# A change to a kernel

A Trainium2 kernel in raw Bass. Each change is traced through the code before it is run; then its result is given, and at the end why.

## The inputs

From the reference program:

~~~python
kernel_name = 'mk_adj_resnorm_d2_adj_r2_2f5a1f'
_drawn_inputs = setup_inputs
def setup_inputs(seed: int=0):
    np.random.seed(seed)
    _w = jnp.asarray
    def _rec_inputs():
        import jax
        import jax.numpy as jnp
        _gk = jax.random.key(seed)
        x = -9.806e-05 + 1 * jax.random.normal(jax.random.fold_in(_gk, 1), (4096, 64), jnp.float32)
        _a = jax.random.bernoulli(jax.random.fold_in(_gk, 2), 0.000488281, (4096, 4096))
        _a = jnp.logical_or(_a, jnp.swapaxes(_a, -1, -2))
        _a = jnp.logical_or(_a, jnp.eye(4096, dtype=bool))
        adj = _a.astype(jnp.int32)
        return (x, adj)
    x, adj = _rec_inputs()
    def _L0_gnn_setup():
        import jax, jax.numpy as jnp
        import numpy as np
        N = 4096
        D = 64
        NEG_INF = -9000000000000000.0
        LEAKY_SLOPE = 0.01
        key = jax.random.key(seed)
        k1, k2, k3 = jax.random.split(key, 3)
        h = jax.random.normal(k1, (N, D), dtype=jnp.float32)
        adj = jax.random.randint(k2, (N, N), 0, 2, dtype=jnp.int32)
        bound = float(np.sqrt(6.0 / (2 * D + 1)))
        a = jax.random.uniform(k3, (2 * D, 1), dtype=jnp.float32, minval=-bound, maxval=bound)
        return {'h': h, 'adj': adj, 'a': a}
    _L0_gnn_all = _L0_gnn_setup()
    _L0_gnn_in = {k: v for k, v in _L0_gnn_all.items() if k in ('a',)}
    del _L0_gnn_all
    def _L1_gnn_setup():
        import jax, jax.numpy as jnp
        import numpy as np
        ALPHA = 0.2
        NEG_INF = -9000000000000000.0
        key = jax.random.key(seed)
        k1, k2, k3, k4 = jax.random.split(key, 4)
        N, F_IN, F_OUT = (512, 64, 64)
        h = jax.random.normal(k1, (N, F_IN), dtype=jnp.float32)
        adj = jax.random.randint(k2, (N, N), 0, 2, dtype=jnp.int32)
        lim_W = 1.414 * np.sqrt(6.0 / (F_IN + F_OUT))
        W = jax.random.uniform(k3, (F_IN, F_OUT), minval=-lim_W, maxval=lim_W, dtype=jnp.float32)
        lim_a = 1.414 * np.sqrt(6.0 / (2 * F_OUT + 1))
        a = jax.random.uniform(k4, (2 * F_OUT, 1), minval=-lim_a, maxval=lim_a, dtype=jnp.float32)
        return {'h': h, 'adj': adj, 'W': W, 'a': a}
    _L1_gnn_all = _L1_gnn_setup()
    _L1_gnn_in = {k: v for k, v in _L1_gnn_all.items() if k in ('W', 'a')}
    del _L1_gnn_all
    return {'x': x, 'adj': adj, 'L0_gnn_a': _L0_gnn_in['a'], 'L1_gnn_W': _L1_gnn_in['W'], 'L1_gnn_a': _L1_gnn_in['a']}
def setup_inputs(seed=0):
    import zlib
    import numpy as np
    out = dict(_drawn_inputs(seed))
    spreads = {}
    factors = {}
    for name, (base, spread) in spreads.items():
        noise = np.random.default_rng([zlib.crc32(name.encode()), seed]).standard_normal(out[name].shape)
        drawn = base * np.exp(spread * noise) if base else spread * noise
        out[name] = jnp.asarray(drawn.astype(out[name].dtype))
    for name, factor in factors.items():
        out[name] = (out[name] * factor).astype(out[name].dtype)
    return out
~~~

## The kernel

This version passes the check below.

~~~python
from contextlib import ExitStack
import concourse.bass as bass
from concourse import mybir
P = 128
N = 4096
F = 64
NQ = 8
TI = 4
KB = 8
NB = 4
ROWS = TI * P
UNIT = TI * N // KB
VCOLS = 1664
FD = F + 1
SPLIT = 3
WC = SPLIT * FD
SR = 4
MR = 2
SLOPE = (0.01, 0.2)
EPS = 1e-5
NO_EDGE = 0x30
EPI = (13, 17)
EARLY = 6
WEIGH_V, WEIGH_A = 6, 4
ALU = mybir.AluOpType
ACT = mybir.ActivationFunctionType
AX = mybir.AxisListType
F32 = mybir.dt.float32
BF16 = mybir.dt.bfloat16
FP8 = mybir.dt.float8e4
I32 = mybir.dt.int32
U32 = mybir.dt.uint32
U16 = mybir.dt.uint16
U8 = mybir.dt.uint8
I8 = mybir.dt.int8
def fast_attention(nc, x, adj, a0, w1, a1, x1_dram, out):
    with ExitStack() as ctx:
        def sb(name, shape, dt):
            return ctx.enter_context(nc.sbuf_tensor(name, shape, dt))
        def ps(name, shape, dt):
            return ctx.enter_context(nc.psum_tensor(name, shape, dt))
        def sem(name):
            return ctx.enter_context(nc.semaphore(name))
        mask_t = sb("mask_t", [P, NQ, KB, TI, P], U32)
        adj_in = sb("adj_in", [P, 2, UNIT], I32)
        enc = sb("enc", [P, 2, UNIT // NB], F32)
        neg = sb("neg", [P, SR, ROWS, NB], I8)
        pos = sb("pos", [P, MR, ROWS, NB], I8)
        wmov = sb("wmov", [P, KB * NB, 2 * WC], BF16)
        val = sb("val", [P, KB * NB, FD], F32)
        prod = sb("prod", [P, 2, NB, FD], F32)
        xt = sb("xt", [F, ROWS], F32)
        scr = sb("scr", [P, 2, 2 * TI * FD], F32)
        resid = sb("resid", [P, TI, F], F32)
        xout = sb("xout", [P, TI, F], F32)
        ident = sb("ident", [P, P], F32)
        ones = sb("ones", [P, P], F32)
        att0 = sb("att0", [P, 2, F], F32)
        att1 = sb("att1", [F, 2], F32)
        wl1 = sb("wl1", [F, 2 * F], F32)
        proj = sb("proj", [F, F + 2], F32)
        dcol = sb("dcol", [P, 2, KB * NB], F32)
        scol = sb("scol", [P, 2, NQ, TI], F32)
        scur = sb("scur", [P, TI], F32)
        dcen = sb("dcen", [P, KB * NB], F32)
        scen = sb("scen", [P, 2, NQ * TI], F32)
        bcol = sb("bcol", [P, 2, KB * NB], F32)
        acol = sb("acol", [P, 2, 2, NQ, TI], F32)
        stat = sb("stat", [P, 2], F32)
        gst = sb("gst", [2, 4], F32)
        cmax = sb("cmax", [P, 2, 2], F32)
        meanv = sb("meanv", [P, F], F32)
        small = sb("small", [P, 6, TI], F32)
        bst = sb("bst", [P, TI, 6], F32)
        mv = sb("mv", [P, TI, 2], F32)
        def spare(q, half):
            flat = mask_t[:, q, :, :, :].rearrange("p k t i -> p (k t i)").bitcast(F32)
            return flat[:, half * NQ * TI * F:(half + 1) * NQ * TI * F].rearrange("p (t d) -> p t d", d=F)
        x_all, s_prod, d_prod = spare(NQ - 1, 0), spare(NQ - 1, 1), spare(NQ - 2, 0)
        acc = [ps(f"acc{t}", [P, 512], F32) for t in range(TI)]
        tb = ps("tb", [P, TI, P], F32)
        pg = ps("pg", [P, 512], F32)
        srcb = ps("srcb", [P, 2, 512], F32)
        x_landed = sem("x_landed")
        val_landed = sem("val_landed")
        w_landed = sem("w_landed")
        adj_landed = [sem(f"adj_landed{i}") for i in range(2)]
        res_landed = sem("res_landed")
        stored = sem("stored")
        ones_set = sem("ones_set")
        ident_zero = sem("ident_zero")
        ident_set = sem("ident_set")
        ones_col = sem("ones_col")
        wt_turned = sem("wt_turned")
        wt_copied = sem("wt_copied")
        wa_ready = sem("wa_ready")
        proj_set = sem("proj_set")
        s_mult = sem("s_mult")
        d_mult = sem("d_mult")
        s_set = sem("s_set")
        d_set = sem("d_set")
        enc_vec = sem("enc_vec")
        enc_pool = sem("enc_pool")
        turned = sem("turned")
        masked = sem("masked")
        rows_turned = sem("rows_turned")
        xt_set = sem("xt_set")
        projected = sem("projected")
        grp_set = sem("grp_set")
        scur_set = sem("scur_set")
        spread = sem("spread")
        stat_set = sem("stat_set")
        stat_turned = sem("stat_turned")
        gst_set = sem("gst_set")
        max_spread = sem("max_spread")
        cmax_set = sem("cmax_set")
        dcen_set = sem("dcen_set")
        b_set = sem("b_set")
        scen_set = sem("scen_set")
        a_set = sem("a_set")
        w_vec = sem("w_vec")
        w_act = sem("w_act")
        mean_sum = sem("mean_sum")
        mean_ps = sem("mean_ps")
        mean_set = sem("mean_set")
        signs = sem("signs")
        negs = sem("negs")
        poss = sem("poss")
        mm_done = sem("mm_done")
        acc_ready = sem("acc_ready")
        acc_free = sem("acc_free")
        pdone = [sem(f"pdone{i}") for i in range(2)]
        recips = sem("recips")
        bn_part = sem("bn_part")
        bn_done = sem("bn_done")
        elu_exp = sem("elu_exp")
        adj_v = adj.rearrange("(q t p) (k j) -> q k p t j", t=TI, p=P, k=KB)
        x_v = x.rearrange("(q t p) d -> q p t d", t=TI, p=P)
        x1_v = x1_dram.rearrange("(q t p) d -> q p t d", t=TI, p=P)
        out_v = out.rearrange("(q t p) d -> q p t d", t=TI, p=P)
        enc8 = enc[:, :, :].bitcast(U8)
        neg16 = neg[:, :, :, :].rearrange("p r i b -> p r (i b)").bitcast(U16)
        pos16 = pos[:, :, :, :].rearrange("p r i b -> p r (i b)").bitcast(U16)
        neg8 = neg[:, :, :, :].bitcast(FP8)
        pos8 = pos[:, :, :, :].bitcast(FP8)
        part = scr[:, 0, :].rearrange("p (t s c) -> p t s c", t=TI, s=2)
        num = scr[:, 1, 0:TI * FD].rearrange("p (t c) -> p t c", t=TI)
        tmp = scr[:, 1, TI * FD:2 * TI * FD].rearrange("p (t c) -> p t c", t=TI)
        zero_row, den, rden, var, rstd, mhalf = (small[:, i, :] for i in range(6))
        def wide(col, c):
            return col.unsqueeze(2).broadcast_to([P, TI, c])
        def later(count):
            return not isinstance(count, int) or count > 0
        def apart(eng, count):
            if not isinstance(count, int):
                eng.nop(nofuse=True)
        def is_first(q):
            return isinstance(q, int) and q == 0
        def is_last(q):
            return isinstance(q, int) and q == NQ - 1
        def all_supertiles(eng, body):
            for layer in range(2):
                body(layer, 0)
                with eng.Fori(1, NQ - 1) as q:
                    body(layer, q)
                body(layer, NQ - 1)
        def ahead(layer, q, k, steps):
            if layer == 1 or is_last(q) and k + steps >= KB:
                return None
            return q + (k + steps) // KB, (k + steps) % KB
        def before(layer, q):
            if is_first(q):
                return None if layer == 0 else (0, NQ - 1, NQ - 1)
            return layer, q - 1, NQ * layer + q - 1
        block = ctx.enter_context(nc.Block())
        @block.sync
        def _(sp):
            sp.dma_start(x_all, x.rearrange("(t p) d -> p t d", p=P)).then_inc(x_landed, 16)
            sp.dma_start(att0[:, :, :], a0.rearrange("(s d) o -> o s d", s=2).partition_broadcast(P)
                         .rearrange("p o s d -> p (o s) d")).then_inc(w_landed, 16)
            def load_adj(q, k):
                if later(KB * q + k - 1):
                    sp.wait_ge(enc_vec, KB * q + k - 1)
                    sp.wait_ge(enc_pool, KB * q + k - 1)
                sp.dma_start(adj_in[:, k % 2, :].rearrange("p (t j) -> p t j", t=TI), adj_v[q, k]).then_inc(adj_landed[k % 2], 16)
            load_adj(0, 0)
            for k in range(KB):
                sp.dma_start(val[:, NB * k:NB * (k + 1), 0:F], x.rearrange("(k p b) d -> k p b d", p=P, b=NB)[k])\
                    .then_inc(val_landed, 16)
            for half in range(2):
                sp.dma_start(att1[:, half:half + 1], a1[half * F:(half + 1) * F, :]).then_inc(w_landed, 16)
            sp.dma_start(wl1[:, 0:F], w1).then_inc(w_landed, 16)
            load_adj(0, 1)
            def store(q):
                sp.wait_ge(pdone[1], EPI[1] * (q + 1))
                sp.dma_start(out_v[q], xout[:, :, :]).then_inc(stored, 16)
            def load_resid(layer, q):
                if layer == 1 and is_first(q):
                    sp.wait_ge(pdone[0], EPI[0] * NQ - 4)
                elif later(q):
                    sp.wait_ge(pdone[layer], EPI[layer] * q - 4)
                if layer == 1:
                    sp.wait_ge(stored, 16 * NQ)
                sp.dma_start(resid[:, :, :], (x_v if layer == 0 else x1_v)[q]).then_inc(res_landed, 16)
            def body(layer, q):
                for k in range(KB):
                    if ahead(layer, q, k, 2):
                        load_adj(*ahead(layer, q, k, 2))
                if layer == 1 and not is_first(q):
                    store(q - 1)
                load_resid(layer, q)
            all_supertiles(sp, body)
            store(NQ - 1)
            sp.wait_ge(stored, 16 * 2 * NQ)
        @block.gpsimd
        def _(pool):
            nc.gpsimd.memset(ident[:, :], 0.0).then_inc(ident_zero, 1)
            nc.gpsimd.memset(ones[:, :], 1.0).then_inc(ones_set, 1)
            nc.gpsimd.memset(mhalf, -0.5).then_inc(ones_set, 1)
            pool.wait_ge(ident_zero, 1)
            nc.gpsimd.affine_select(out=ident[:, :], in_=ident[:, :], compare_op=ALU.not_equal, fill=1.0,
                                    base=0, pattern=[[-1, P]], channel_multiplier=1).then_inc(ident_set, 1)
            nc.gpsimd.memset(val[:, :, F:FD], 1.0).then_inc(ones_col, 1)
            pool.wait_ge(ones_set, 2)
            def encode(q, k):
                pool.wait_ge(adj_landed[k % 2], 16 * (4 * q + k // 2 + 1))
                if later(KB * q + k - 1):
                    pool.wait_ge(turned, KB * q + k - 1)
                apart(pool, q)
                nc.gpsimd.tensor_scalar(enc8[:, k % 2, VCOLS:UNIT], adj_in[:, k % 2, VCOLS:UNIT], 0.0, float(NO_EDGE),
                                        ALU.is_gt, ALU.add).then_inc(enc_pool, 1)
            def epilogue_sums(layer, q, Q):
                done, base = pdone[layer], EPI[layer] * q
                numf, tmpf = num[:, :, 0:F], tmp[:, :, 0:F]
                pool.wait_ge(acc_free, TI * (Q + 1))
                pool.wait_ge(a_set, 2 * (layer + 1))
                nc.gpsimd.tensor_tensor(num, part[:, :, 0, :], wide(acol[:, layer, 0, q, :], FD), ALU.mult)\
                    .then_inc(done, 1)
                nc.gpsimd.tensor_tensor(tmp, part[:, :, 1, :], wide(acol[:, layer, 1, q, :], FD), ALU.mult)\
                    .then_inc(done, 1)
                pool.wait_ge(done, base + 2)
                nc.gpsimd.tensor_tensor(num, num, tmp, ALU.add).then_inc(done, 1)
            def epilogue_empty_rows(layer, q, Q):
                done, base = pdone[layer], EPI[layer] * q
                numf, tmpf = num[:, :, 0:F], tmp[:, :, 0:F]
                pool.wait_ge(done, base + 3)
                apart(pool, q)
                nc.gpsimd.tensor_scalar(zero_row, num[:, :, F], 0.0, None, ALU.is_equal).then_inc(done, 1)
                pool.wait_ge(done, base + 4)
                nc.gpsimd.tensor_tensor(den, num[:, :, F], zero_row, ALU.add).then_inc(done, 1)
                pool.wait_ge(mean_set, layer + 1)
                nc.gpsimd.tensor_tensor(tmpf, wide(zero_row, F), meanv[:, :].unsqueeze(1)
                                        .broadcast_to([P, TI, F]), ALU.mult).then_inc(done, 1)
                pool.wait_ge(done, base + 6)
                nc.gpsimd.tensor_tensor(numf, numf, tmpf, ALU.add).then_inc(done, 1)
            def epilogue_divide(layer, q, Q):
                done, base = pdone[layer], EPI[layer] * q
                numf, tmpf = num[:, :, 0:F], tmp[:, :, 0:F]
                pool.wait_ge(recips, Q + 1)
                pool.wait_ge(done, base + 7)
                nc.gpsimd.tensor_tensor(numf, numf, wide(rden, F), ALU.mult).then_inc(done, 1)
                pool.wait_ge(done, base + 8)
                if layer == 1:
                    apart(pool, q)
                    nc.gpsimd.tensor_scalar(tmpf, numf, 0.0, None, ALU.min).then_inc(done, 1)
                    pool.wait_ge(done, base + 9)
                    apart(pool, q)
                    nc.gpsimd.tensor_scalar(numf, numf, 0.0, None, ALU.max).then_inc(done, 1)
                    pool.wait_ge(elu_exp, q + 1)
                    apart(pool, q)
                    nc.gpsimd.tensor_scalar(tmpf, tmpf, -1.0, None, ALU.add).then_inc(done, 1)
                    pool.wait_ge(done, base + 11)
                    nc.gpsimd.tensor_tensor(numf, numf, tmpf, ALU.add).then_inc(done, 1)
                    pool.wait_ge(done, base + 12)
                pool.wait_ge(res_landed, 16 * (Q + 1))
                nc.gpsimd.tensor_tensor(numf, numf, resid[:, :, :], ALU.add).then_inc(done, 1)
            def epilogue_norm(layer, q, Q):
                done, end = pdone[layer], EPI[layer] * (q + 1)
                numf = num[:, :, 0:F]
                pool.wait_ge(bn_done, TI * (Q + 1))
                apart(pool, q)
                nc.gpsimd.tensor_scalar(var, mv[:, :, 1], EPS, None, ALU.add).then_inc(done, 1)
                pool.wait_ge(done, end - 3)
                nc.gpsimd.tensor_tensor(rstd, var, mhalf, ALU.pow).then_inc(done, 1)
                nc.gpsimd.tensor_tensor(numf, numf, wide(mv[:, :, 0], F), ALU.subtract).then_inc(done, 1)
            def epilogue_end(layer, q, Q):
                done, end = pdone[layer], EPI[layer] * (q + 1)
                numf = num[:, :, 0:F]
                pool.wait_ge(done, end - 1)
                if later(Q):
                    pool.wait_ge(stored, 16 * Q)
                if layer == 1:
                    pool.wait_ge(rows_turned, NQ)
                elif later(q):
                    pool.wait_ge(rows_turned, q)
                nc.gpsimd.tensor_tensor(xout[:, :, :], numf, wide(rstd, F), ALU.mult).then_inc(done, 1)
            encode(0, 0)
            encode(0, 1)
            def body(layer, q):
                done = before(layer, q)
                stages = {0: epilogue_sums, 1: epilogue_empty_rows, 2: epilogue_divide, 4: epilogue_norm, 5: epilogue_end}
                for k in range(KB):
                    if ahead(layer, q, k, 2):
                        encode(*ahead(layer, q, k, 2))
                    if done is not None and k in stages:
                        stages[k](*done)
            all_supertiles(pool, body)
            epilogue_sums(1, NQ - 1, 2 * NQ - 1)
            epilogue_empty_rows(1, NQ - 1, 2 * NQ - 1)
            epilogue_divide(1, NQ - 1, 2 * NQ - 1)
            epilogue_norm(1, NQ - 1, 2 * NQ - 1)
            epilogue_end(1, NQ - 1, 2 * NQ - 1)
        @block.scalar
        def _(act):
            act.wait_ge(wt_turned, 1)
            nc.scalar.copy(wl1[:, F:2 * F], pg[0:F, 0:F]).then_inc(wt_copied, 1)
            def exps_of_d(layer, c0, c1, n):
                act.wait_ge(dcen_set, n + 1)
                nc.scalar.activation(bcol[:, 0, c0:c1], dcen[:, c0:c1], ACT.Exp).then_inc(b_set, 1)
                nc.scalar.activation(bcol[:, 1, c0:c1], dcen[:, c0:c1], ACT.Exp, scale=SLOPE[layer])\
                    .then_inc(b_set, 1)
            def exps_of_s(layer):
                act.wait_ge(scen_set, 2 * (layer + 1))
                for side, scale in ((0, 1 - SLOPE[layer]), (1, SLOPE[layer] - 1)):
                    nc.scalar.activation(acol[:, layer, side, :, :].rearrange("p q t -> p (q t)"),
                                         scen[:, side, :], ACT.Exp, scale=scale).then_inc(a_set, 1)
            def round_parts(layer, g):
                w = wmov[:, NB * g:NB * g + NB]
                for lot in range(2):
                    for side in range(2):
                        c = side * WC + lot * FD
                        act.wait_ge(w_vec, WEIGH_V * (NQ * layer + g) + 2 * lot + side + 1)
                        nc.scalar.copy(w[:, :, c:c + FD], prod[:, side, :, :]).then_inc(w_act, 1)
            def copy_turned(g):
                act.wait_ge(rows_turned, g + 1)
                if later(g):
                    act.wait_ge(projected, g)
                nc.scalar.copy(xt[:, :], pg[0:F, :]).then_inc(xt_set, 1)
            def store_first(g):
                act.wait_ge(pdone[0], EPI[0] * (g + 1))
                act.dma_start(x1_v[g], xout[:, :, :]).then_inc(stored, 16)
            def elu(q):
                act.wait_ge(pdone[1], EPI[1] * q + 9)
                nc.scalar.activation(tmp[:, :, 0:F], tmp[:, :, 0:F], ACT.Exp).then_inc(elu_exp, 1)
            def body(layer, q):
                Q = NQ * layer + q
                done = before(layer, q)
                for k in range(KB):
                    if layer == 0 and is_first(q):
                        round_parts(0, k)
                    u = KB * Q + k
                    if k == 0:
                        act.wait_ge(spread, Q + 1)
                    if later(u - SR + 1):
                        act.wait_ge(mm_done, u - SR + 1)
                    apart(act, q)
                    for b in range(NB):
                        c = NB * k + b
                        if layer == 1 and is_first(q) and k == KB - 1 and b == 0:
                            copy_turned(NQ - 1)
                            store_first(NQ - 1)
                            exps_of_d(1, NB * (EARLY + 1), NB * KB, 3)
                            round_parts(1, 7)
                        ins = nc.scalar.activation(neg[:, k % SR, :, b], srcb[:, q % 2, :], ACT.Sign,
                                                   bias=dcol[:, layer, c:c + 1])
                    ins.then_inc(signs, 1)
                    if layer == 0 and done is not None and k == KB - 1:
                        copy_turned(done[1])
                        store_first(done[1])
                    if layer == 0 and is_last(q):
                        if k == 1:
                            exps_of_d(1, 0, NB * EARLY, 1)
                        if k >= 3:
                            round_parts(1, k - 3)
                    if layer == 1 and is_first(q):
                        if k == 0:
                            exps_of_d(1, NB * EARLY, NB * (EARLY + 1), 2)
                        if k < 2:
                            round_parts(1, k + 5)
                    if done is not None and done[0] == 1 and k == 5:
                        elu(done[1])
                if layer == 1 and is_first(q):
                    exps_of_s(1)
            exps_of_d(0, 0, KB * NB, 0)
            exps_of_s(0)
            all_supertiles(act, body)
            elu(NQ - 1)
        @block.vector
        def _(dve):
            def encode(q, k):
                dve.wait_ge(adj_landed[k % 2], 16 * (4 * q + k // 2 + 1))
                if later(KB * q + k - 1):
                    dve.wait_ge(turned, KB * q + k - 1)
                apart(dve, q)
                nc.vector.tensor_scalar(enc8[:, k % 2, 0:VCOLS], adj_in[:, k % 2, 0:VCOLS], 0.0, float(NO_EDGE),
                                        ALU.is_gt, ALU.add).then_inc(enc_vec, 1)
            def extract(q, k):
                dve.wait_ge(turned, KB * q + k + 1)
                apart(dve, q)
                nc.vector.tensor_scalar(mask_t[:, q, k, :, :], tb[:, :, :].bitcast(U32),
                                        0x01010101, 6, ALU.bitwise_and, ALU.logical_shift_left).then_inc(masked, 1)
            def over_rows(a):
                return a.unsqueeze(1).broadcast_to([P, NQ * TI, F])
            def find_max(layer, chunks):
                nc.vector.tensor_reduce(stat[:, 0:1], dcol[:, layer, 0:chunks], AX.X, ALU.max).then_inc(stat_set, 1)
            def spread_max(layer):
                dve.wait_ge(stat_turned, layer + 1)
                nc.vector.tensor_reduce(gst[0:1, 0:1], pg[0:1, 0:P], AX.X, ALU.max).then_inc(gst_set, 1)
            def centre(layer, c0, c1):
                dve.wait_ge(cmax_set, layer + 1)
                nc.vector.tensor_scalar(dcen[:, c0:c1], dcol[:, layer, c0:c1], cmax[:, layer, 0:1], None,
                                        ALU.subtract).then_inc(dcen_set, 1)
            def take_max(layer):
                dve.wait_ge(max_spread, layer + 1)
                nc.vector.tensor_copy(cmax[:, layer, 0:1], pg[:, P:P + 1]).then_inc(cmax_set, 1)
            def clip_s(layer):
                flat = scol[:, layer, :, :].rearrange("p q t -> p (q t)")
                nc.vector.tensor_scalar(scen[:, 0, :], flat, cmax[:, layer, 0:1], 0.0, ALU.add, ALU.min)\
                    .then_inc(scen_set, 1)
                nc.vector.tensor_scalar(scen[:, 1, :], flat, cmax[:, layer, 0:1], 0.0, ALU.add, ALU.max)\
                    .then_inc(scen_set, 1)
            def set_scur(Q, layer, q):
                if later(Q):
                    dve.wait_ge(spread, Q)
                nc.vector.tensor_copy(scur[:, :], scol[:, layer, q, :]).then_inc(scur_set, 1)
            def weigh(layer, g):
                n = NQ * layer + g
                cs = slice(NB * g, NB * g + NB)
                w = wmov[:, NB * g:NB * g + NB]
                if layer == 1:
                    dve.wait_ge(mm_done, KB * (NQ - 1) + g + 1)
                for side in range(2):
                    if later(n):
                        dve.wait_ge(w_vec, WEIGH_V * n)
                    nc.vector.tensor_tensor(prod[:, side, :, :], val[:, cs, :], bcol[:, side, cs].unsqueeze(2)
                                            .broadcast_to([P, NB, FD]), ALU.mult).then_inc(w_vec, 1)
                for side in range(2):
                    dve.wait_ge(w_act, WEIGH_A * n + side + 1)
                    nc.vector.tensor_tensor(prod[:, side, :, :], prod[:, side, :, :],
                                            w[:, :, side * WC:side * WC + FD], ALU.subtract).then_inc(w_vec, 1)
                for side in range(2):
                    c = side * WC + FD
                    dve.wait_ge(w_act, WEIGH_A * n + 2 + side + 1)
                    nc.vector.tensor_tensor(w[:, :, c + FD:c + 2 * FD], prod[:, side, :, :], w[:, :, c:c + FD],
                                            ALU.subtract).then_inc(w_vec, 1)
            def negative(layer, q, k):
                u = KB * (NQ * layer + q) + k
                bits = mask_t[:, q, k, :, :].rearrange("p t i -> p (t i)").bitcast(U16)
                dve.wait_ge(signs, u + 1)
                if layer == 0:
                    dve.wait_ge(masked, u + 1)
                nc.vector.tensor_tensor(neg16[:, k % SR, :], neg16[:, k % SR, :], bits, ALU.bitwise_and)\
                    .then_inc(negs, 1)
            def positive(layer, q, k):
                u = KB * (NQ * layer + q) + k
                bits = mask_t[:, q, k, :, :].rearrange("p t i -> p (t i)").bitcast(U16)
                if later(u - MR + 1):
                    dve.wait_ge(mm_done, u - MR + 1)
                dve.wait_ge(negs, u + 1)
                nc.vector.tensor_tensor(pos16[:, k % MR, :], neg16[:, k % SR, :], bits, ALU.bitwise_xor)\
                    .then_inc(poss, 1)
            def sum_parts(layer, q, Q):
                if layer == 1 and is_first(q):
                    dve.wait_ge(pdone[0], EPI[0] * NQ)
                elif later(q):
                    dve.wait_ge(pdone[layer], EPI[layer] * q)
                for t in range(TI):
                    if t < TI - 1:
                        dve.wait_ge(acc_ready, (TI - 1) * Q + t + 1)
                    else:
                        dve.wait_ge(mm_done, KB * (Q + 1))
                    nc.vector.tensor_reduce(
                        part[:, t, :, :],
                        acc[t][:, 0:2 * WC].rearrange("p (s r c) -> p s c r", s=2, r=SPLIT),
                        AX.X, ALU.add).then_inc(acc_free, 1)
            def take_reciprocal(layer, q):
                dve.wait_ge(pdone[layer], EPI[layer] * q + 5)
                nc.vector.reciprocal(rden, den).then_inc(recips, 1)
            def take_stats(layer, q, Q):
                dve.wait_ge(pdone[layer], EPI[layer] * (q + 1) - 4)
                for t in range(TI):
                    nc.vector.bn_stats(bst[:, t, :], num[:, t, 0:F]).then_inc(bn_part, 1)
                dve.wait_ge(bn_part, TI * (Q + 1))
                apart(dve, q)
                for t in range(TI):
                    nc.vector.bn_aggr(mv[:, t, :], bst[:, t, :]).then_inc(bn_done, 1)
            def group_values(g):
                dve.wait_ge(projected, g + 1)
                v = pg[:, 0:NB * FD].rearrange("p (b c) -> p b c", c=FD)
                vv = val[:, :, :].rearrange("p (g b) c -> p g b c", b=NB)
                dd = dcol[:, 1, :].rearrange("p (g b) -> p g b", b=NB)
                nc.vector.tensor_copy(vv[:, g, :, 0:F], v[:, :, 0:F]).then_inc(grp_set, 1)
                nc.vector.tensor_copy(dd[:, g, :], v[:, :, F]).then_inc(grp_set, 1)
                nc.vector.tensor_copy(scol[:, 1, g, :], pg[:, NB * FD:NB * FD + TI]).then_inc(grp_set, 1)
            def sum_values():
                nc.vector.tensor_reduce(meanv[:, :], val[:, :, 0:F].rearrange("p c f -> p f c"), AX.X, ALU.add)\
                    .then_inc(mean_sum, 1)
            def take_mean(layer):
                dve.wait_ge(mean_ps, layer + 1)
                nc.vector.tensor_scalar(meanv[:, :], pg[:, 0:F], 1.0 / N, None, ALU.mult).then_inc(mean_set, 1)
            dve.wait_ge(w_landed, 16 * 4)
            dve.wait_ge(x_landed, 16)
            nc.vector.tensor_tensor(s_prod, x_all, over_rows(att0[:, 0, :]), ALU.mult).then_inc(s_mult, 1)
            encode(0, 0)
            dve.wait_ge(s_mult, 1)
            nc.vector.tensor_reduce(scol[:, 0, :, :].rearrange("p q t -> p (q t)"), s_prod, AX.X, ALU.add)\
                .then_inc(s_set, 1)
            dve.wait_ge(val_landed, 16 * KB)
            nc.vector.tensor_tensor(d_prod, val[:, :, 0:F], over_rows(att0[:, 1, :]), ALU.mult).then_inc(d_mult, 1)
            encode(0, 1)
            dve.wait_ge(d_mult, 1)
            nc.vector.tensor_reduce(dcol[:, 0, :], d_prod, AX.X, ALU.add).then_inc(d_set, 1)
            dve.wait_ge(s_set, 1)
            set_scur(0, 0, 0)
            dve.wait_ge(d_set, 1)
            find_max(0, KB * NB)
            nc.vector.tensor_copy(proj[:, 0:F], wl1[:, 0:F]).then_inc(proj_set, 1)
            dve.wait_ge(wa_ready, 1)
            nc.vector.tensor_copy(proj[:, F:F + 1], pg[0:F, F + 1:F + 2]).then_inc(proj_set, 1)
            nc.vector.tensor_copy(proj[:, F + 1:F + 2], pg[0:F, F:F + 1]).then_inc(proj_set, 1)
            extract(0, 0)
            spread_max(0)
            take_max(0)
            centre(0, 0, KB * NB)
            clip_s(0)
            dve.wait_ge(b_set, 2)
            def body(layer, q):
                Q = NQ * layer + q
                done = before(layer, q)
                for k in range(KB):
                    if layer == 0 and is_first(q):
                        weigh(0, k)
                    if layer == 1 and is_first(q) and k == KB - 1:
                        group_values(NQ - 1)
                        dve.wait_ge(grp_set, 3 * NQ)
                        centre(1, NB * (EARLY + 1), NB * KB)
                        clip_s(1)
                        dve.wait_ge(b_set, 8)
                        weigh(1, 7)
                    if done is not None:
                        if k == 3:
                            take_reciprocal(*done[0:2])
                        if k == (5 if done[0] == 0 else 7):
                            take_stats(*done)
                    if ahead(layer, q, k, 2):
                        encode(*ahead(layer, q, k, 2))
                    negative(layer, q, k)
                    positive(layer, q, k)
                    if done is not None and k == 0:
                        sum_parts(*done)
                    if ahead(layer, q, k, 1):
                        extract(*ahead(layer, q, k, 1))
                    if done is not None:
                        if layer == 0 and k == 7:
                            group_values(done[1])
                    if k == 2:
                        if not is_last(q):
                            set_scur(Q + 1, layer, q + 1)
                        elif layer == 0:
                            set_scur(NQ, 1, 0)
                    if layer == 0 and is_first(q):
                        if k == 5:
                            sum_values()
                        if k == 7:
                            take_mean(0)
                    if layer == 0 and is_last(q):
                        if k == 0:
                            dve.wait_ge(grp_set, 3 * (NQ - 2))
                            find_max(1, NB * EARLY)
                        if k == 1:
                            spread_max(1)
                            take_max(1)
                            centre(1, 0, NB * EARLY)
                            dve.wait_ge(b_set, 4)
                        if k >= 3:
                            weigh(1, k - 3)
                    if layer == 1 and is_first(q):
                        if k == 0:
                            dve.wait_ge(grp_set, 3 * (NQ - 1))
                            centre(1, NB * EARLY, NB * (EARLY + 1))
                            weigh(1, 5)
                        if k == 1:
                            dve.wait_ge(b_set, 6)
                            weigh(1, 6)
                        if k == 7:
                            sum_values()
                            take_mean(1)
            all_supertiles(dve, body)
            last = (1, NQ - 1, 2 * NQ - 1)
            sum_parts(*last)
            take_reciprocal(*last[0:2])
            take_stats(*last)
        @block.tensor
        def _(pe):
            pe.wait_ge(ident_set, 1)
            pe.wait_ge(w_landed, 16 * 4)
            nc.tensor.transpose(pg[0:F, 0:F], wl1[:, 0:F], ident[0:F, 0:F]).then_inc(wt_turned, 1)
            pe.wait_ge(wt_copied, 1)
            nc.tensor.matmul(pg[0:F, F:F + 2], wl1[:, F:2 * F], att1[:, :], start=True, stop=True)\
                .then_inc(wa_ready, 1)
            def turn_masks(q, k):
                n = KB * q + k
                pe.wait_ge(enc_vec, n + 1)
                pe.wait_ge(enc_pool, n + 1)
                if later(n):
                    pe.wait_ge(masked, n)
                for t in range(TI):
                    ins = nc.tensor.transpose(tb[:, t, :], enc[:, k % 2, t * P:(t + 1) * P], ident[:, :])
                ins.then_inc(turned, 1)
            def spread_rows(Q, bank):
                pe.wait_ge(scur_set, Q + 1)
                if later(Q - 1):
                    pe.wait_ge(signs, KB * (Q - 1))
                for t in range(TI):
                    ins = nc.tensor.matmul(srcb[:, bank, t * P:(t + 1) * P], scur[:, t:t + 1].broadcast_to([P, P]),
                                           ident[:, :], start=True, stop=True)
                ins.then_inc(spread, 1)
            def turn_stat(layer):
                pe.wait_ge(stat_set, layer + 1)
                nc.tensor.transpose(pg[0:1, 0:P], stat[:, 0:1], ident[:, :]).then_inc(stat_turned, 1)
            def spread_stat(layer):
                pe.wait_ge(gst_set, layer + 1)
                nc.tensor.matmul(pg[:, P:P + 1], ones[0:1, :], gst[0:1, 0:1], start=True, stop=True)\
                    .then_inc(max_spread, 1)
            def turn_group(g):
                pe.wait_ge(pdone[0], EPI[0] * (g + 1))
                pe.wait_ge(mean_set, 1)
                if later(g):
                    pe.wait_ge(grp_set, 3 * g)
                if is_last(g):
                    pe.wait_ge(cmax_set, 2)
                apart(pe, g)
                for t in range(TI):
                    ins = nc.tensor.transpose(pg[0:F, t * P:(t + 1) * P], xout[:, t, :], ident[:, :])
                ins.then_inc(rows_turned, 1)
            def project_group(g):
                pe.wait_ge(xt_set, g + 1)
                pe.wait_ge(proj_set, 3)
                for b in range(NB):
                    nc.tensor.matmul(pg[:, b * FD:(b + 1) * FD], xt[:, b:ROWS:NB], proj[:, 0:FD],
                                     start=True, stop=True)
                for t in range(TI):
                    c = NB * FD + t
                    ins = nc.tensor.matmul(pg[:, c:c + 1], xt[:, t * P:(t + 1) * P], proj[:, FD:FD + 1],
                                           start=True, stop=True)
                ins.then_inc(projected, 1)
            def products(layer, q, k):
                Q = NQ * layer + q
                u = KB * Q + k
                pe.wait_ge(negs, u + 1)
                pe.wait_ge(poss, u + 1)
                apart(pe, q)
                if is_first(q):
                    pe.wait_ge(w_vec, WEIGH_V * (NQ * layer + k + 1))
                for t in range(TI):
                    if k == 0 and later(Q):
                        pe.wait_ge(acc_free, TI * (Q - 1) + t + 1)
                        apart(pe, q)
                    for b in range(NB):
                        c = NB * k + b
                        for side, m in enumerate((pos8[:, k % MR], neg8[:, k % SR])):
                            first = k == 0 and b == 0 and side == 0
                            last = k == KB - 1 and b == NB - 1 and side == 1
                            ins = nc.tensor.matmul(
                                acc[t][:, side * WC:(side + 1) * WC], m[:, t * P:(t + 1) * P, b],
                                wmov[:, c, side * WC:(side + 1) * WC], start=first, stop=last, skip_group_check=True)
                    if k == KB - 1 and t < TI - 1:
                        ins.then_inc(acc_ready, 1)
                ins.then_inc(mm_done, 1)
            def spread_mean(layer):
                pe.wait_ge(mean_sum, layer + 1)
                if layer == 0:
                    pe.wait_ge(cmax_set, 1)
                else:
                    pe.wait_ge(grp_set, 3 * NQ)
                nc.tensor.matmul(pg[:, 0:F], ones[:, :], meanv[:, :], start=True, stop=True).then_inc(mean_ps, 1)
            pe.wait_ge(ones_set, 2)
            turn_masks(0, 0)
            spread_rows(0, 0)
            pe.wait_ge(proj_set, 3)
            turn_stat(0)
            spread_stat(0)
            def body(layer, q):
                Q = NQ * layer + q
                done = before(layer, q)
                for k in range(KB):
                    if ahead(layer, q, k, 1):
                        turn_masks(*ahead(layer, q, k, 1))
                    if layer == 0 and done is not None:
                        if k == 6:
                            turn_group(done[1])
                        if k == 7:
                            project_group(done[1])
                    if layer == 0 and is_first(q) and k == 6:
                        spread_mean(0)
                    if layer == 0 and is_last(q) and k == 1:
                        pe.wait_ge(grp_set, 3 * (NQ - 2))
                        turn_stat(1)
                        spread_stat(1)
                    if layer == 1 and is_first(q):
                        if k == 5:
                            turn_group(NQ - 1)
                        if k == 6:
                            project_group(NQ - 1)
                    if k == 3:
                        if not is_last(q):
                            spread_rows(Q + 1, (q + 1) % 2)
                        elif layer == 0:
                            spread_rows(NQ, 0)
                    products(layer, q, k)
                if layer == 1 and is_first(q):
                    spread_mean(1)
            all_supertiles(pe, body)
def program(nc, x, adj, a0, w1, a1, x1_dram, out):
    fast_attention(nc, x, adj, a0, w1, a1, x1_dram, out)
def kernel(x, adj, L0_gnn_a, L1_gnn_W, L1_gnn_a):
    import numpy as _np
    import concourse.bacc as _bacc
    from concourse import mybir as _mybir
    from concourse.bass_utils import run_bass_kernel_spmd as _run
    nc = _bacc.Bacc("TRN2", target_bir_lowering=False, num_devices=1)
    arrays, args = {}, []
    for name, a in (("x", x), ("adj", adj), ("a0", L0_gnn_a), ("w1", L1_gnn_W), ("a1", L1_gnn_a)):
        a = _np.ascontiguousarray(a)
        arrays[f"in_{name}"] = a
        args.append(nc.dram_tensor(f"in_{name}", a.shape, _mybir.dt.from_np(a.dtype), kind="ExternalInput").ap())
    args.append(nc.dram_tensor("x1_rows", (N, F), F32, kind="Internal").ap())
    args.append(nc.dram_tensor("out_0", (N, F), F32, kind="ExternalOutput").ap())
    program(nc, *args)
    r = _run(nc, [arrays], core_ids=[0])
    return r.results[0]["out_0"]
~~~

## The check

Each version is built for the chip and then run in the instruction-level simulator with its race detector on. The run must end, and the outputs must be finite and agree with the reference within bounds. A version can fail by a data race, a semaphore race, a deadlock, NaN or inf, wrong values, a read of memory that it has not written, or a refusal by the build. The simulator fills memory that was never written with NaN and refuses most reads of bytes that still belong to an earlier tile.

## Change 1, to the kernel above

~~~diff
--- before.py
+++ after.py
@@ -10,7 +10,7 @@
 NB = 4
 ROWS = TI * P
 UNIT = TI * N // KB
-VCOLS = 1664
+LEAD = 2
 FD = F + 1
 SPLIT = 3
 WC = SPLIT * FD
@@ -42,7 +42,7 @@
         def sem(name):
             return ctx.enter_context(nc.semaphore(name))
         mask_t = sb("mask_t", [P, NQ, KB, TI, P], U32)
-        adj_in = sb("adj_in", [P, 2, UNIT], I32)
+        adj_in = sb("adj_in", [P, 4, UNIT // 2], I32)
         enc = sb("enc", [P, 2, UNIT // NB], F32)
         neg = sb("neg", [P, SR, ROWS, NB], I8)
         pos = sb("pos", [P, MR, ROWS, NB], I8)
@@ -84,7 +84,7 @@
         x_landed = sem("x_landed")
         val_landed = sem("val_landed")
         w_landed = sem("w_landed")
-        adj_landed = [sem(f"adj_landed{i}") for i in range(2)]
+        adj_landed = [sem(f"adj_landed{i}") for i in range(4)]
         res_landed = sem("res_landed")
         stored = sem("stored")
         ones_set = sem("ones_set")
@@ -99,8 +99,7 @@
         d_mult = sem("d_mult")
         s_set = sem("s_set")
         d_set = sem("d_set")
-        enc_vec = sem("enc_vec")
-        enc_pool = sem("enc_pool")
+        encoded = sem("encoded")
         turned = sem("turned")
         masked = sem("masked")
         rows_turned = sem("rows_turned")
@@ -134,7 +133,7 @@
         bn_part = sem("bn_part")
         bn_done = sem("bn_done")
         elu_exp = sem("elu_exp")
-        adj_v = adj.rearrange("(q t p) (k j) -> q k p t j", t=TI, p=P, k=KB)
+        adj_v = adj.rearrange("(q h t p) (k j) -> q k h p t j", h=2, t=TI // 2, p=P, k=KB)
         x_v = x.rearrange("(q t p) d -> q p t d", t=TI, p=P)
         x1_v = x1_dram.rearrange("(q t p) d -> q p t d", t=TI, p=P)
         out_v = out.rearrange("(q t p) d -> q p t d", t=TI, p=P)
@@ -161,8 +160,9 @@
         def all_supertiles(eng, body):
             for layer in range(2):
                 body(layer, 0)
-                with eng.Fori(1, NQ - 1) as q:
-                    body(layer, q)
+                with eng.Fori(0, (NQ - 2) // 2) as i:
+                    body(layer, 2 * i + 1)
+                    body(layer, 2 * i + 2)
                 body(layer, NQ - 1)
         def ahead(layer, q, k, steps):
             if layer == 1 or is_last(q) and k + steps >= KB:
@@ -179,10 +179,12 @@
             sp.dma_start(att0[:, :, :], a0.rearrange("(s d) o -> o s d", s=2).partition_broadcast(P)
                          .rearrange("p o s d -> p (o s) d")).then_inc(w_landed, 16)
             def load_adj(q, k):
-                if later(KB * q + k - 1):
-                    sp.wait_ge(enc_vec, KB * q + k - 1)
-                    sp.wait_ge(enc_pool, KB * q + k - 1)
-                sp.dma_start(adj_in[:, k % 2, :].rearrange("p (t j) -> p t j", t=TI), adj_v[q, k]).then_inc(adj_landed[k % 2], 16)
+                for half in range(2):
+                    if later(KB * q + k - 1):
+                        sp.wait_ge(encoded, 2 * (KB * q + k - 2) + half + 1)
+                    slot = 2 * (k % 2) + half
+                    sp.dma_start(adj_in[:, slot, :].rearrange("p (t j) -> p t j", t=TI // 2), adj_v[q, k, half])\
+                        .then_inc(adj_landed[slot], 16)
             load_adj(0, 0)
             for k in range(KB):
                 sp.dma_start(val[:, NB * k:NB * (k + 1), 0:F], x.rearrange("(k p b) d -> k p b d", p=P, b=NB)[k])\
@@ -191,6 +193,7 @@
                 sp.dma_start(att1[:, half:half + 1], a1[half * F:(half + 1) * F, :]).then_inc(w_landed, 16)
             sp.dma_start(wl1[:, 0:F], w1).then_inc(w_landed, 16)
             load_adj(0, 1)
+            load_adj(0, 2)
             def store(q):
                 sp.wait_ge(pdone[1], EPI[1] * (q + 1))
                 sp.dma_start(out_v[q], xout[:, :, :]).then_inc(stored, 16)
@@ -204,8 +207,8 @@
                 sp.dma_start(resid[:, :, :], (x_v if layer == 0 else x1_v)[q]).then_inc(res_landed, 16)
             def body(layer, q):
                 for k in range(KB):
-                    if ahead(layer, q, k, 2):
-                        load_adj(*ahead(layer, q, k, 2))
+                    if ahead(layer, q, k, LEAD + 1):
+                        load_adj(*ahead(layer, q, k, LEAD + 1))
                 if layer == 1 and not is_first(q):
                     store(q - 1)
                 load_resid(layer, q)
@@ -222,13 +225,6 @@
                                     base=0, pattern=[[-1, P]], channel_multiplier=1).then_inc(ident_set, 1)
             nc.gpsimd.memset(val[:, :, F:FD], 1.0).then_inc(ones_col, 1)
             pool.wait_ge(ones_set, 2)
-            def encode(q, k):
-                pool.wait_ge(adj_landed[k % 2], 16 * (4 * q + k // 2 + 1))
-                if later(KB * q + k - 1):
-                    pool.wait_ge(turned, KB * q + k - 1)
-                apart(pool, q)
-                nc.gpsimd.tensor_scalar(enc8[:, k % 2, VCOLS:UNIT], adj_in[:, k % 2, VCOLS:UNIT], 0.0, float(NO_EDGE),
-                                        ALU.is_gt, ALU.add).then_inc(enc_pool, 1)
             def epilogue_sums(layer, q, Q):
                 done, base = pdone[layer], EPI[layer] * q
                 numf, tmpf = num[:, :, 0:F], tmp[:, :, 0:F]
@@ -294,14 +290,10 @@
                 elif later(q):
                     pool.wait_ge(rows_turned, q)
                 nc.gpsimd.tensor_tensor(xout[:, :, :], numf, wide(rstd, F), ALU.mult).then_inc(done, 1)
-            encode(0, 0)
-            encode(0, 1)
             def body(layer, q):
                 done = before(layer, q)
                 stages = {0: epilogue_sums, 1: epilogue_empty_rows, 2: epilogue_divide, 4: epilogue_norm, 5: epilogue_end}
                 for k in range(KB):
-                    if ahead(layer, q, k, 2):
-                        encode(*ahead(layer, q, k, 2))
                     if done is not None and k in stages:
                         stages[k](*done)
             all_supertiles(pool, body)
@@ -388,12 +380,15 @@
         @block.vector
         def _(dve):
             def encode(q, k):
-                dve.wait_ge(adj_landed[k % 2], 16 * (4 * q + k // 2 + 1))
-                if later(KB * q + k - 1):
-                    dve.wait_ge(turned, KB * q + k - 1)
-                apart(dve, q)
-                nc.vector.tensor_scalar(enc8[:, k % 2, 0:VCOLS], adj_in[:, k % 2, 0:VCOLS], 0.0, float(NO_EDGE),
-                                        ALU.is_gt, ALU.add).then_inc(enc_vec, 1)
+                for half in range(2):
+                    slot = 2 * (k % 2) + half
+                    dve.wait_ge(adj_landed[slot], 16 * (4 * q + k // 2 + 1))
+                    if half == 0 and later(KB * q + k - 1):
+                        dve.wait_ge(turned, KB * q + k - 1)
+                    apart(dve, q)
+                    nc.vector.tensor_scalar(enc8[:, k % 2, half * UNIT // 2:(half + 1) * UNIT // 2],
+                                            adj_in[:, slot, :], 0.0, float(NO_EDGE), ALU.is_gt, ALU.add)\
+                        .then_inc(encoded, 1)
             def extract(q, k):
                 dve.wait_ge(turned, KB * q + k + 1)
                 apart(dve, q)
@@ -519,10 +514,13 @@
             nc.vector.tensor_copy(proj[:, F:F + 1], pg[0:F, F + 1:F + 2]).then_inc(proj_set, 1)
             nc.vector.tensor_copy(proj[:, F + 1:F + 2], pg[0:F, F:F + 1]).then_inc(proj_set, 1)
             extract(0, 0)
+            encode(0, 2)
             spread_max(0)
             take_max(0)
             centre(0, 0, KB * NB)
             clip_s(0)
+            extract(0, 1)
+            dve.wait_ge(ones_col, 1)
             dve.wait_ge(b_set, 2)
             def body(layer, q):
                 Q = NQ * layer + q
@@ -542,14 +540,14 @@
                             take_reciprocal(*done[0:2])
                         if k == (5 if done[0] == 0 else 7):
                             take_stats(*done)
-                    if ahead(layer, q, k, 2):
-                        encode(*ahead(layer, q, k, 2))
+                    if ahead(layer, q, k, LEAD + 1):
+                        encode(*ahead(layer, q, k, LEAD + 1))
                     negative(layer, q, k)
                     positive(layer, q, k)
                     if done is not None and k == 0:
                         sum_parts(*done)
-                    if ahead(layer, q, k, 1):
-                        extract(*ahead(layer, q, k, 1))
+                    if ahead(layer, q, k, LEAD):
+                        extract(*ahead(layer, q, k, LEAD))
                     if done is not None:
                         if layer == 0 and k == 7:
                             group_values(done[1])
@@ -600,8 +598,7 @@
                 .then_inc(wa_ready, 1)
             def turn_masks(q, k):
                 n = KB * q + k
-                pe.wait_ge(enc_vec, n + 1)
-                pe.wait_ge(enc_pool, n + 1)
+                pe.wait_ge(encoded, 2 * (n + 1))
                 if later(n):
                     pe.wait_ge(masked, n)
                 for t in range(TI):
@@ -680,12 +677,13 @@
             pe.wait_ge(proj_set, 3)
             turn_stat(0)
             spread_stat(0)
+            turn_masks(0, 1)
             def body(layer, q):
                 Q = NQ * layer + q
                 done = before(layer, q)
                 for k in range(KB):
-                    if ahead(layer, q, k, 1):
-                        turn_masks(*ahead(layer, q, k, 1))
+                    if ahead(layer, q, k, LEAD):
+                        turn_masks(*ahead(layer, q, k, LEAD))
                     if layer == 0 and done is not None:
                         if k == 6:
                             turn_group(done[1])
~~~

### Trace

1. The diff in order.
- `VCOLS` goes; `LEAD = 2` arrives.
- `adj_in` becomes four half slots, [P, 4, 1024] I32, in place of two of 2048.
- `adj_landed` becomes four semaphores; `enc_vec` and `enc_pool` become one, `encoded`.
- `adj_v` gains an `h` axis, t=2.
- `all_supertiles` runs `Fori(0, 3)` with bodies 2i+1 and 2i+2.
- SP loads halves, adds `load_adj(0, 2)`, and runs three units ahead.
- Pool loses `encode`, its two prologue calls and the body call.
- DVE encodes both halves, adds `encode(0, 2)`, `extract(0, 1)` and a wait on `ones_col`; it encodes 3 ahead and extracts 2 ahead.
- PE waits on `encoded`, adds `turn_masks(0, 1)`, and turns 2 ahead.

2. Layout. UNIT = 4*4096/8 = 2048. `adj_in` stays 16 KiB per partition. Row index under `(q h t p)` is q*512 + (2h+t)*128 + p, the old order with old t = 2h+t. Half 0 holds old t 0 and 1 at bytes 0..1023 of `enc8`; `half * UNIT // 2` gives 0 and 1024, and `(half+1) * UNIT // 2` gives 1024 and 2048. Each t takes 512 bytes, which is 128 F32 words, matching `enc[:, k % 2, t * P:(t + 1) * P]`. All 2048 bytes are written, so no NaN fill remains. The U8 output and I32 input are in SBUF on VectorE, both legal.

3. Slot reuse in `adj_in`. With n = 8q+k, half h of unit n is encoded by increment 2n+h+1 of `encoded`. The load of unit n overwrites unit n-2, and waits for `2 * (KB * q + k - 2) + half + 1`, exactly that increment. n=1: `later(0)` is false and slots 2, 3 are fresh. n=2: waits 1 then 2. n=63: waits 123 then 124. Closed.

4. `adj_landed[slot]`. Each slot takes four loads per supertile. Unit (0,2) needs 16*(0+1+1)=32 on slots 0 and 1; unit (7,7) needs 16*(28+3+1)=512 on slots 2 and 3, and 32 loads occur. Could two loads on one semaphore be in flight together? The later load waits for the encode of the former, which waited for the full count. The Trainium skill's DMA page warns about shared semaphores in flight; that overlap does not occur here.

5. `enc` reuse. Encode n overwrites slot n%2, last turned as unit n-2. It waits `turned` >= n-1, which includes unit n-2. Only half 0 waits, but half 1 is behind it in the same stream. n=2 waits 1, met by `turn_masks(0, 0)`. PE turns n after `encoded` >= 2(n+1), both halves complete. Closed.

6. `tb`, one bank. PE writes it for n after `masked` >= n; DVE reads it after `turned` >= n+1. A lead of two changes neither pairing. A single buffer now serves a longer lead, so does order cycle? Taken next.

7. Prologue. DVE: encode 0, encode 1, extract 0, encode 2, `spread_max`, `take_max`, centre, clip, extract 1. PE: turn 0, `spread_rows`, `turn_stat`, `spread_stat`, turn 1.
- Encode 2 needs `turned` 1 and load 2. SP issues load 2 after `encoded` 1 and 2, both from DVE's encode 0, which needs only `w_landed`, `x_landed` and load 0. All of those DMAs are queued ahead of load 2.
- `spread_max` needs `stat_turned`: PE reaches it once `proj_set` is 3, which DVE gives before extract 0.
- Turn 1 needs `encoded` 4 and `masked` 1, both already given. Extract 1 then sees `turned` 2. No cycle.

8. First trip n=0. PE turn 2 needs `encoded` 6 and `masked` 2: given by encode 2 and extract 1 in the prologue. DVE step 0 encode 3 needs `turned` 2, given; load 3 waits `encoded` 3 and 4, given. Extract 2 needs `turned` 3, from PE step 0, ahead of its `products`. General n: PE's turn n+2 needs encode n+2 and extract n+1, both in DVE step n-1. DVE step n-1's extract n+1 needs turn n+1 from PE step n-1. Positive waits `mm_done` >= u-1, products up to u-2. Acyclic.

9. Side work between those. PE step 6 of supertile 0 runs `spread_mean(0)` on `mean_sum` from DVE step 5, and turn 8 needs `masked` 8 from extract 7, also step 5. `take_mean(0)` in step 7 needs `mean_ps` from PE step 6; before it, extract 9 needs turn 9 from PE step 7, which needs encode 9 from DVE step 6. At (7,1) PE's `spread_stat(1)` waits for `gst_set`, produced after DVE's extract (7,3); PE turned (7,3) earlier in that same step. `group_values` in step 7 needs `projected`, which PE emits before its products. No stall.

10. Ends. Supertile 7: SP and encode run through k=4 to (7,7); extract and turn through k=5 to (7,7). `ahead` returns None beyond. Loop: i = 0,1,2 gives q = 1..6. A middle trip, q=3, k=5, encodes (4,0) on slots 0 and 1: `adj_landed` wait 16*17=272, and units 0,2,...,32 are 17 loads. `srcb` bank `q % 2` with q=2i+1 or 2i+2 keeps the old values. `Q`, wait counts and DRAM indices remain affine in i.

11. Mask aliases. `x_all` and `s_prod` lie in q=7, `d_prod` in q=6. The earliest extract into q=6 is at supertile 5, k=6, long after the DVE reductions, completed through `s_set` and `d_set` waits. `negative` still waits `masked` >= u+1; `positive` follows it.

12. What did the removed Pool work order? `enc_pool` on PE and SP came after the Pool memset of `val[:, :, F:FD]`. The multiply in `weigh(0, 0)` reads that column. The new `dve.wait_ge(ones_col, 1)` stands before all `weigh` calls. `ident` and `ones` reach PE by `ident_set` and `ones_set` 2. `mhalf` is covered by Pool's own `ones_set` wait. The DMAs write only `0:F` of `val`, disjoint bytes.

13. Pool now runs freely: can `epilogue_sums` overwrite `num` early? It waits `acc_free` TI*(Q+1), and `sum_parts` first waits `pdone[layer]` >= EPI*q, the whole previous epilogue. `resid` reuse still rests on `pdone` and `res_landed`; `xout` on `stored` and `rows_turned`. None used encode counts. SP's `load_resid(q)` now follows load (q+1,2), which needs encode (q+1,0) at DVE step 5; its take_stats there needs only the residual of q-1. Fine.

14. Weighing. Each changed count matches its producer, every removed edge has a replacement, and the start order is acyclic. The riskiest new access is DVE's read of the ones column without Pool's encode edge, closed by `dve.wait_ge(ones_col, 1)`. The remaining doubt is the builder's treatment of index expressions in 2i+1. The forecast is a pass.

Verdict before the run: it passes the check (chance of passing: 90 in 100).

### Result

The version passed the check.

## Why change 1 passed

A near version failed with a data race:

~~~text
RaceCondition: Single-core race (core 0)
READ(val) without proper synchronization with prior op WRITE(val) which is Pool instruction #10, but this READ is only synchronized with Pool instructions through #9.
Prior Instruction I-550 :  PL Memset out=[dt.float32@val_set+64:[[2080, 128], [65, 32]]] mode=Const constant=1065353216  update:S[ones_col]++1
Current Instruction I-1715 : DVE TensorTensor wait:S[b_set]>=2 out=[dt.float32@prod_set:[[520, 128], [1, 260]]] in=[dt.float32@val_set:[[2080, 128], [1, 260]], dt.float32@bcol_set:[[64, 128], [1, 4], [0, 65]]] op=AluOpType.mult  update:S[w_vec]++1
~~~

From that version to this one:

~~~diff
--- before.py
+++ after.py
@@ -521,4 +521,5 @@
             clip_s(0)
             extract(0, 1)
+            dve.wait_ge(ones_col, 1)
             dve.wait_ge(b_set, 2)
             def body(layer, q):
~~~

The place that could most easily break is the ones column of `val`. Pool writes it once with `nc.gpsimd.memset(val[:, :, F:FD], 1.0).then_inc(ones_col, 1)`, and DVE reads it in `weigh(0, 0)` through `val[:, cs, :]`.

In the passing kernel before the change nothing waited on `ones_col`. Pool's `encode(0, 0)` followed the memset in Pool's stream, PE's `turn_masks` waited for `enc_pool`, and DVE's `extract` waited for `turned`. The change removes that chain. What still reaches DVE through PE is `ident_set` and `ones_set`, whose instructions stand before the memset.

The near version lacks only `dve.wait_ge(ones_col, 1)`. Its message pairs Pool Memset I-550 with DVE TensorTensor I-1715, which waits only for `b_set` at 2. It says the read is synchronized with Pool only through #9, while the memset is #10; #9 is likely the `affine_select`. The added wait orders exactly this pair.

The deciding rule, that a cross-engine read needs a semaphore path from its write, is in the message and in the Trainium skill's architecture overview: engines run in parallel and synchronize only through semaphores.

The longer lead also holds. The load of unit n waits for the matching half of unit n-2, and `turned` and `masked` still alternate on the single `tb`.

The trace in hindsight. The forecast was right. Step 12 decided it: it asked what the removed Pool encode had ordered, found the ones column, and closed it with `dve.wait_ge(ones_col, 1)`. The near version's message confirms that this edge is needed. Recounted: unit 63 waits for `encoded` 123 and 124, unit (4,0) for 272 after 17 loads, unit (7,7) for 512, and `Fori(0, 3)` covers supertiles 1 to 6. The pass settles, for the build and the simulator, the doubt in step 14 about index expressions in 2i+1, and the absence of a cycle argued in steps 7 to 9. No chip run is shown: not run.

To carry over. When an engine's work is moved to another engine, list the earlier writes on the old engine that its semaphore also ordered, and check that each later reader on another engine still has a wait that covers them, here the one-time memset of a constant column.
